# A change to a kernel

A Trainium2 kernel in raw Bass. Each change is traced through the code before it is run; then its result is given, and at the end why.

## The inputs

From the reference program:

~~~python
kernel_name = 'mk_seq_preln_d2_jaxref_r4_8d7461'
~~~

The reference program's inputs, by name, type and shape:

~~~text
L0_attn_X: float32 [8, 512, 256]
L0_attn_w_G: float32 [8, 4, 256]
L0_attn_b_G: float32 [8, 4]
L0_attn_w_K: float32 [8, 64, 256]
L0_attn_w_V: float32 [8, 64, 256]
L0_attn_w_Q: float32 [8, 64, 256]
L0_attn_w_O: float32 [512, 256]
L0_attn_init_K_rec: float32 [4, 32, 64]
L0_attn_init_V_rec: float32 [4, 32, 64]
L0_ffn_ln1_weight: float32 [256]
L0_ffn_ln1_bias: float32 [256]
L0_ffn_ln2_weight: float32 [256]
L0_ffn_ln2_bias: float32 [256]
L0_ffn_qkv_weight: float32 [384, 256]
L0_ffn_proj_weight: float32 [256, 256]
L0_ffn_router_weight: float32 [256, 8]
L0_ffn_moe_w1: float32 [8, 256, 512]
L0_ffn_moe_w2: float32 [8, 512, 256]
L1_attn_WQ: float32 [16, 16, 256]
L1_attn_WK: float32 [16, 16, 256]
L1_attn_WV: float32 [16, 16, 256]
L1_attn_WO: float32 [256, 256]
L1_attn_gamma: float32 [256]
L1_attn_beta: float32 [256]
L1_ffn_w_gate: int32 [768, 256]
L1_ffn_w_up: int32 [768, 256]
L1_ffn_w_down: int32 [256, 768]
~~~

## The kernel

This version passes the check below. Parts that the changes do not touch are left out, as marked.

~~~python
from contextlib import ExitStack
import numpy as np
import concourse.bass as bass
from concourse import mybir
F32 = mybir.dt.float32
BF16 = mybir.dt.bfloat16
I32 = mybir.dt.int32
U32 = mybir.dt.uint32
ALU = mybir.AluOpType
ACT = mybir.ActivationFunctionType
AX = mybir.AxisListType
P = 128
NB, T, D = 8, 512, 256
NT = NB * T // P
TS = T // P
KC = D // P
EPS = 1e-5
H0, E0, L0, DK = 8, 4, 32, 64
WIN = L0 + T
NH, NKV, HD = 16, 4, 16
QG = NH // NKV
QKVW = NKV * (QG + 2) * HD
NE, FE = 8, 512
# ... lines 24 to 29 left out
def bc(ap, shape):
    return ap.broadcast_to(shape)
class Chain:
    def __init__(self, eng, sem, base=0):
        self.eng, self.sem, self.base, self.n = eng, sem, base, 0
    def step(self, ins):
        self.n += 1
        ins.then_inc(self.sem, 1)
        self.eng.wait_ge(self.sem, self.base + self.n)
    def mark(self, ins):
        self.n += 1
        ins.then_inc(self.sem, 1)
        return self.n
    def after(self, n):
        self.eng.wait_ge(self.sem, self.base + n)
def pass_gate(k, eng):
    eng.sem_inc(k.gates_passed, 1)
class Kernel:
# ... lines 48 to 50 left out
    def sb(self, ctx, name, shape, dt=F32):
        return ctx.enter_context(self.nc.sbuf_tensor(name, shape, dt))
    def ps(self, ctx, name, shape, dt=F32):
        return ctx.enter_context(self.nc.psum_tensor(name, shape, dt))
    def sem(self, ctx, name):
        return ctx.enter_context(self.nc.semaphore(name))
def build(nc, a, out):
    k = Kernel(nc, a, out)
    with ExitStack() as ctx:
        k.X = k.sb(ctx, "X", [P, NT, D])
# ... lines 61 to 63 left out
        k.ident = k.sb(ctx, "ident", [P, P])
# ... lines 65 to 70 left out
        k.xT_dram = nc.dram_tensor("x_turned", (P, KC, NB * T), F32, kind="Internal").ap()
        k.y_dram = nc.dram_tensor("expert_out", (SLOTS + P, D), F32, kind="Internal").ap()
        with ExitStack() as c1:
            k.Rec = k.sb(c1, "Rec", [P, NB, WIN, E0])
# ... lines 75 to 96 left out
class RecurrenceWeights:
    def __init__(self, k, ctx):
        self.wg = k.sb(ctx, "wg", [P, KC, H0 * E0])
        self.bg = k.sb(ctx, "bg", [1, H0 * E0])
        self.wkv = k.sb(ctx, "wkv", [P, KC, H0 * P])
        self.ikv = k.sb(ctx, "ikv", [P, E0, L0])
        self.loaded = k.sem(ctx, "r_weights")
        self.a = k.a
    def load(self, sp):
        a = self.a
        sp.dma_start(self.wg[:, :, :], a["wg"].rearrange("(k p) n -> p k n", p=P)).then_inc(self.loaded, 16)
        sp.dma_start(self.bg[:, :], a["bg"]).then_inc(self.loaded, 16)
        sp.dma_start(self.wkv[:, :, :], a["wkv"].rearrange("(k p) n -> p k n", p=P)).then_inc(self.loaded, 16)
        sp.dma_start(self.ikv[:, :, :], a["ikv"]).then_inc(self.loaded, 16)
class WindowWeights:
# ... lines 112 to 127 stand in the diff
        parts = [k.sem(ctx, f"x_part{n}") for n in range(2)]
        const = k.sem(ctx, "const_loaded")
        stats = k.sem(ctx, "x_stats")
        ones_set = k.sem(ctx, "ones_set")
        block = ctx.enter_context(nc.Block())
        @block.sync
        def _(sp):
            for n in range(NB):
                sp.dma_start(k.X[:, n * TS:(n + 1) * TS, :],
                             a["x"][n * T:(n + 1) * T, :].rearrange("(i p) c -> p i c", p=P)
                             ).then_inc(parts[n // (NB // 2)], 16)
            sp.dma_start(k.ident[:, :], a["ident"]).then_inc(const, 16)
            following.load(sp)
# ... lines 141 to 146 left out
        def _(dve):
            for n in range(2):
                dve.wait_ge(parts[n], 64)
                for t in range(n * NT // 2, (n + 1) * NT // 2):
                    nc.vector.bn_stats(k.BST[:, t, :], k.X[:, t, :]).then_inc(stats, 1)
def stats_steps(nc, chain, bst, mean, var, tmp, ready):
    me, mo, ve, vo = bst[:, :, 1], bst[:, :, 4], bst[:, :, 2], bst[:, :, 5]
    m1 = chain.mark(nc.vector.tensor_tensor(mean, me, mo, ALU.add))
    m2 = chain.mark(nc.vector.tensor_tensor(tmp, me, mo, ALU.subtract))
# ... lines 156 to 162 left out
    nc.vector.tensor_scalar(var, var, 1.0 / D, EPS, ALU.mult, ALU.add).then_inc(ready, 1)
class RowStats:
# ... lines 165 to 169 left out
    def sums(self, dve):
# ... lines 171 to 179 left out
    def ready(self, eng, part):
        eng.wait_ge(self.k.ln_root, self.n * 2 + part + 1)
# ... lines 182 to 184 left out
def recurrence(k, w, following):
# ... lines 186 to 190 left out
    NV = len(summed_pairs)
    with ExitStack() as ctx:
        wg, bg, wkv, ikv, weights = w.wg, w.bg, w.wkv, w.ikv, w.loaded
# ... lines 194 to 214 left out
        rows = RowStats(k, ctx)
# ... lines 216 to 265 left out
            def step(i, u, has):
                if has(0):
                    head_sum(i * TS + u, u)
            stream(pool, step)
        @block.tensor
        def _(pe):
# ... lines 272 to 275 left out
            def turned(t, v):
                pe.wait_ge(t_evac, t + 1)
                pe.wait_ge(xn_ready, t + 1)
                for c in range(KC):
                    mm = pe.transpose(psT[:, c, :], XN[:, v % 2, c * P:(c + 1) * P], k.ident[:, :])
                mm.then_inc(t_ready, 1)
# ... lines 282 to 308 left out
            def step(i, u, has):
                g = i * TS + u
                if has(3):
                    turned(g + 3, (u + 3) % TS)
                if has(2):
                    gates(g + 2, (u + 2) % TS)
                if has(1):
                    keys_values(g + 1, (u + 1) % TS)
                if has(-1):
                    sums_turned(g - 1, (u - 1) % TS)
            stream(pe, step)
        @block.scalar
        def _(act):
# ... lines 322 to 325 left out
            def turned(t, v, i):
                act.wait_ge(t_ready, t + 3)
                act.wait_ge(kv_ready, t + 1)
                act.wait_ge(xt_stored[v], i * 16 + 16)
                nc.scalar.copy(XT[:, v, :, :], psT[:, :, :]).then_inc(t_evac, 1)
# ... lines 331 to 334 left out
            def gate(t, v, half):
# ... lines 336 to 341 left out
                for h in range(4 * half, 4 * half + 4):
                    for e in (EV, EV - 1)[:1 + half]:
                        place = h if e == EV else h + HH
                        ins = nc.scalar.activation(gated[:, v % 2, place, :], psKV[v % 2][half][:, h % 4, :], ACT.Copy,
# ... lines 346 to 354 left out
            def step(i, u, has):
                g = i * TS + u
                if has(0):
                    gate(g, u, 1)
                if has(3):
                    turned(g + 3, (u + 3) % TS, i + (u + 3) // TS)
                if has(2):
                    exponential(g + 2, (u + 2) % TS)
                if has(-1):
                    sums_turned(g - 1, (u - 1) % TS, i)
                if has(0):
                    gate(g, u, 0)
            stream(act, step)
        @block.vector
        def _(dve):
            dve.sem_inc(g_gate, 4)
            dve.sem_inc(acc_step, 2 * NV)
# ... lines 372 to 374 left out
            dve.wait_ge(weights, 64)
            def normed(t, v):
                dve.wait_ge(t_ready, t + 1)
                normalise(k, XN[:, v % 2, :], t).then_inc(xn_ready, 1)
            GATE_PARTS = 5
            def gates(t, v, part):
                if part > 0:
                    dve.wait_ge(gate_step, t * 4 + part)
# ... lines 383 to 386 left out
                elif part == 1:
                    nc.vector.reciprocal(G[:, v, :], G[:, v, :]).then_inc(gate_step, 1)
# ... lines 389 to 392 left out
                elif part == 3:
                    nc.vector.tensor_scalar(A[:, v, :], A[:, v, :], 1.0, -1.0, ALU.min, ALU.mult).then_inc(gate_step, 1)
                else:
                    nc.vector.tensor_scalar(A[:, v, :], A[:, v, :], 1.0, None, ALU.add).then_inc(g_gate, 1)
            def head_sum(t, v, gates_after):
# ... lines 398 to 400 left out
                for n, (h, e) in enumerate(summed_pairs):
# ... lines 402 to 405 left out
                    if h == 0:
                        ins = nc.vector.tensor_scalar(acc[:, v % 2, e, :], kv, g, None, ALU.mult)
                    else:
                        dve.wait_ge(acc_step, t * NV + (summed_pairs.index((h - 1, e)) + 1 + 2 * NV))
                        ins = nc.vector.scalar_tensor_tensor(acc[:, v % 2, e, :], kv, g, acc[:, v % 2, e, :],
                                                             ALU.mult, ALU.add)
                    ins.then_inc(acc_step, 1)
                    if gates_after and n % 4 == 3:
                        gates(t + 1, (v + 1) % TS, n // 4)
            def scan(i):
# ... lines 416 to 422 left out
                for e in range(E0):
                    n = nc.vector.tensor_tensor_scan(k.Rec[:, bass.ds(i, 1), L0:WIN, e].rearrange("p a t -> p (a t)"),
                                                     AT[:, e, :], gT[:, e, :], 0.0, ALU.mult, ALU.add)
                n.then_inc(scan_done, 1)
            def step(i, u, has):
                g = i * TS + u
                if isinstance(g, int) and g == 0:
                    rows.ready(dve, 1)
                if has(4):
                    normed(g + 4, u)
                if has(0):
                    head_sum(g, u, has(1))
                elif has(1):
                    for part in range(GATE_PARTS):
                        gates(g + 1, (u + 1) % TS, part)
                if u == 0 and has(-1):
                    scan(i - 1)
            stream(dve, step)
def window_attention(k, w):
    nc, a = k.nc, k.a
# ... lines 443 to 491 stand in the diff
            def __init__(self, j, s, lag):
                w = s - lag
# ... lines 494 to 499 stand in the diff
            return At(j, s, lag)
# ... lines 501 to 691 stand in the diff
    with ExitStack() as ctx:
        wqkv = k.sb(ctx, "wqkv", [P, KC, QKVW])
        lnw, lnb = k.sb(ctx, "ln1w", [P, KC]), k.sb(ctx, "ln1b", [P, KC])
        bst = k.sb(ctx, "p_bst", [P, TS, 6])
        mean, var = k.sb(ctx, "p_mean", [P, TS]), k.sb(ctx, "p_var", [P, TS])
        tmp, rstd = k.sb(ctx, "p_tmp", [P, TS]), k.sb(ctx, "p_rstd", [P, TS])
        XN = k.sb(ctx, "p_XN", [P, TS, D])
        XT = k.sb(ctx, "p_XT", [P, KC, T])
        psT = [k.ps(ctx, f"p_psT{c}", [P, T]) for c in range(KC)]
        psQ = [k.ps(ctx, f"p_psQ{s}", [P, QKVW]) for s in range(4)]
        weights = k.sem(ctx, "p_weights")
# ... lines 703 to 705 left out
        rows = RowStats(k, ctx)
        block = ctx.enter_context(nc.Block())
        @block.sync
        def _(sp):
            sp.dma_start(wqkv[:, :, :], a["qkv1"].rearrange("(k p) n -> p k n", p=P)).then_inc(weights, 16)
            sp.dma_start(lnw[:, :], a["ln1w"]).then_inc(weights, 16)
            sp.dma_start(lnb[:, :], a["ln1b"]).then_inc(weights, 16)
# ... lines 713 to 719 left out
        def _(dve):
            NST = TS * 2 + 6
            rows.sums(dve)
            rows.ready(dve, 1)
            with dve.Fori(0, NB) as i:
# ... lines 725 to 735 left out
                for u in range(TS):
                    hs = k.HS[:, bass.ds(i * TS + u, 1), :].rearrange("p a c -> p (a c)")
                    nc.vector.tensor_scalar(XN[:, u, :], hs, mean[:, u:u + 1], rstd[:, u:u + 1],
                                            ALU.subtract, ALU.mult).then_inc(xn_ready, 1)
                assert ch.n == NST
        @block.tensor
        def _(pe):
            pe.sem_inc(t_ready, 1)
            pe.sem_inc(q_ready, 4)
            pe.wait_ge(weights, 48)
# ... lines 746 to 760 left out
        def _(act):
            act.sem_inc(t_evac, 2)
            act.sem_inc(q_evac, 4)
            act.wait_ge(weights, 48)
# ... lines 765 to 774 left out
def position_attention(k):
    nc, a = k.nc, k.a
    S = NB
# ... lines 778 to 786 left out
    with ExitStack() as ctx:
# ... lines 788 to 792 left out
        mx = k.sb(ctx, "a_mx", [P, S, NH])
# ... lines 794 to 806 left out
        weights, steps = k.sem(ctx, "a_weights"), k.sem(ctx, "a_steps")
        s_made, s_summed = k.sem(ctx, "a_s_made"), k.sem(ctx, "a_s_summed")
        sub_ready, exp_ready, p_ready = k.sem(ctx, "a_sub"), k.sem(ctx, "a_exp"), k.sem(ctx, "a_p")
# ... lines 810 to 817 left out
        def turns(eng, turn):
            turn(0, True, False, False)
            turn(1, True, True, False)
            with eng.Fori(2, TS) as i:
                turn(i, True, True, True)
            turn(TS, False, True, True)
            turn(TS + 1, False, False, True)
# ... lines 825 to 843 left out
        def _(pool):
            def turn(i, entering, leaving, last):
                for m in range(NU + 3):
                    if entering and m < NU:
# ... lines 848 to 850 left out
                        for t in range(t0, t1):
                            ins = score_product(nc.gpsimd, prodS[:, m % 3, t - t0, :], i, s, t)
                        ins.then_inc(s_made, 1)
                    n = m - 3
                    if leaving and n >= 0:
# ... lines 856 to 860 left out
                        for t in range(t0, t1):
                            ins = value_product(nc.gpsimd, prodV[:, n % 3, t - t0, :], i - 1, s, t)
# ... lines 863 to 865 left out
        def _(pe):
# ... lines 867 to 883 left out
            def project(j, s):
                pe.wait_ge(a_evac, j * S + s + 1 + 2)
                pe.wait_ge(h_added, j * S + s + 1)
                for c in range(KC):
                    mm = pe.matmul(psH[s % 2][:, :], AT[:, s % 2, c, :], wp[:, c, :], start=(c == 0), stop=(c == KC - 1))
                mm.then_inc(h_ready, 1)
            def turned(j, s):
                pe.wait_ge(xn_ready, j * S + s + 1)
                pe.wait_ge(t_evac, (j * S + s) * KC + KC)
                for c in range(KC):
                    mm = pe.transpose(psT[s % 2][:, c, :], XN[:, s % 4, c * P:(c + 1) * P], k.ident[:, :])
                mm.then_inc(t_ready, 1)
# ... lines 896 to 903 left out
            def turn(i, entering, leaving, last):
                for s in range(S + 4):
                    if leaving and s < S:
                        attended(i - 1, s)
                    if leaving and 1 <= s <= S:
                        project(i - 1, s - 1)
                    if last and 3 <= s < S + 3:
                        turned(i - 2, s - 3)
                    if last and s >= 4:
                        logits(i - 2, s - 4)
            turns(pe, turn)
        @block.scalar
        def _(act):
# ... lines 917 to 920 left out
            def turn(i, entering, leaving, last):
# ... lines 922 to 947 left out
        def _(dve):
# ... lines 949 to 964 left out
            def own_value(j, n):
# ... lines 966 to 968 left out
                for t in range(t0, t1):
                    ins = value_product(nc.vector, ownV[:, n, t - t0, :], j, s, t)
# ... lines 971 to 978 left out
            def add(j, s, ch):
                dve.wait_ge(h_ready, j * S + s + 1 + 2)
                hs = k.HS[:, bass.ds(j + s * TS, 1), :].rearrange("p a c -> p (a c)")
                ch.step(nc.vector.tensor_tensor(hs, hs, psH[s % 2][:, :], ALU.add))
                pass_gate(k, dve)
                nc.vector.bn_stats(k.BST[:, bass.ds(j + s * TS, 1), :].rearrange("p a c -> p (a c)"), hs).then_inc(h_added, 1)
# ... lines 985 to 991 left out
            def normed(j, s):
                dve.wait_ge(t_ready, j * S + s + 1)
                hs = k.HS[:, bass.ds(j + s * TS, 1), :].rearrange("p a c -> p (a c)")
                nc.vector.tensor_scalar(XN[:, s % 4, :], hs, mean[:, s:s + 1], rstd[:, s:s + 1],
                                        ALU.subtract, ALU.mult).then_inc(xn_ready, 1)
# ... lines 997 to 999 left out
            def turn(i, entering, leaving, last):
# ... lines 1001 to 1040 left out
def route(k, following):
    nc, a = k.nc, k.a
    with ExitStack() as ctx:
        before = k.sb(ctx, "before", [P, P])
# ... lines 1045 to 1049 left out
        both = k.sb(ctx, "both", [P, NT, NE])
        seen = k.sb(ctx, "seen", [P, NT, NE])
# ... lines 1052 to 1059 left out
        weights, steps = k.sem(ctx, "o_weights"), k.sem(ctx, "o_steps")
        d_ready, d_exp = k.sem(ctx, "o_d_ready"), k.sem(ctx, "o_d_exp")
        m_ready, r_ready = k.sem(ctx, "o_m_ready"), k.sem(ctx, "o_r_ready")
        row_ready, free = k.sem(ctx, "o_row_ready"), k.sem(ctx, "o_row_free")
        sent = [k.sem(ctx, f"o_sent{s}") for s in range(2)]
        rows = RowStats(k, ctx)
# ... lines 1066 to 1169 left out
        psY = [k.ps(ctx, f"e_psY{s}", [P, 2, D]) for s in range(2)]
# ... lines 1171 to 1174 left out
        x_ready, x_evac = k.sem(ctx, "e_x_ready"), k.sem(ctx, "e_x_evac")
        h_ready, h_done = k.sem(ctx, "e_h_ready"), k.sem(ctx, "e_h_done")
        y_ready, y_evac = k.sem(ctx, "e_y_ready"), k.sem(ctx, "e_y_evac")
# ... lines 1178 to 1197 left out
            def turn(i, c):
                pe.wait_ge(x_loaded[c % 2], i * (16 * N // 2) + 16 * (c // 2 + 1))
                pe.wait_ge(x_evac, (i * N + c) * 2 + 2)
                for j in range(2):
                    for kc in range(KC):
                        mm = pe.transpose(psX[:, kc, j * P:(j + 1) * P], XE[:, c % 2, j, kc * P:(kc + 1) * P], k.ident[:, :])
                mm.then_inc(x_ready, 1)
# ... lines 1205 to 1283 left out
        self.wo = k.sb(ctx, "n_wo", [P, KC, D])
# ... lines 1285 to 1289 left out
        self.loaded = k.sem(ctx, "n_weights")
# ... lines 1291 to 1305 left out
def retention(k, w):
    nc, a = k.nc, k.a
    with ExitStack() as ctx:
        wqkv, wo, gam, bet = w.wqkv, w.wo, w.gam, w.bet
        rotC, rotS, causal, carry, group = w.rotC, w.rotS, w.causal, w.carry, w.group
        weights = w.loaded
# ... lines 1312 to 1322 left out
        V = k.sb(ctx, "n_V", [P, 2, D])
        Vpar = [k.sb(ctx, f"Vpar{par}", [P, 2, D]) for par in range(2)]
        KT = k.sb(ctx, "n_KT", [P, 2, KC, P])
        QT = k.sb(ctx, "n_QT", [P, KC, P])
# ... lines 1327 to 1331 left out
        R = k.sb(ctx, "n_R", [P, 2, KC, P])
# ... lines 1333 to 1335 left out
        RN = k.sb(ctx, "n_RN", [P, KC, P])
        RT = k.sb(ctx, "n_RT", [P, KC, P])
# ... lines 1338 to 1342 left out
        psS = [k.ps(ctx, f"n_psS{s}", [P, KC, 2, P]) for s in range(2)]
# ... lines 1344 to 1346 left out
        sq_ready, m_ready, m_root = k.sem(ctx, "n_sq_ready"), k.sem(ctx, "n_m_ready"), k.sem(ctx, "n_m_root")
# ... lines 1348 to 1350 left out
        x_ready, x_evac = k.sem(ctx, "n_x_ready"), k.sem(ctx, "n_x_evac")
        s_ready, s_masked = k.sem(ctx, "n_s_ready"), k.sem(ctx, "n_s_masked")
        r_ready, r_read = k.sem(ctx, "n_r_ready"), k.sem(ctx, "n_r_read")
        st_ready, st_done = k.sem(ctx, "n_st_ready"), k.sem(ctx, "n_st_done")
        z_ready, z_added = k.sem(ctx, "n_z_ready"), k.sem(ctx, "n_z_added")
# ... lines 1356 to 1379 left out
        def _(pe):
# ... lines 1381 to 1390 left out
            def project(g, s):
                pe.wait_ge(xt_evac, g + 2)
                pe.wait_ge(rot_done, g + 1)
                for c in range(KC):
                    mm = pe.matmul(psQK[:, :], XT[:, c, :], wqkv[:, c, 0:2 * D], start=(c == 0), stop=(c == KC - 1))
                mm.then_inc(qk_ready, 1)
                pe.wait_ge(v_evac, g + 1)
                pe.wait_ge(z_added, g + 1)
                for c in range(KC):
                    mm = pe.matmul(psV[:, :], XT[:, c, :], wqkv[:, c, 2 * D:], start=(c == 0), stop=(c == KC - 1))
                mm.then_inc(v_ready, 1)
# ... lines 1402 to 1428 left out
            def from_chunk(g, s, half):
                u = (s - 1) % TS
                pe.wait_ge(s_masked, g * 4 + 2 * half + 2 + 2)
                for r in (2 * half, 2 * half + 1):
                    for c in range(KC):
                        for par in range(2):
                            h = (c * 4 + r) * 2
                            mm = pe.matmul(psR[32 * r:32 * r + 32, c, :], Vpar[par][:, u % 2, h * DH:(h + 2) * DH],
                                           ST[:, r, c, par, :], start=False, stop=(r == 3 and c == 1 and par == 1),
                                           skip_group_check=True)
# ... lines 1439 to 1480 left out
        def _(act):
# ... lines 1482 to 1497 left out
            def values(g, s):
                act.wait_ge(v_ready, g + 1)
                nc.scalar.copy(V[:, s % 2, :], psV[:, :])
                for par in range(2):
                    def side(x):
                        return x.rearrange("p (g h d) -> p g h d", h=2, d=DH)[:, :, par, :]
                    ins = nc.scalar.copy(side(Vpar[par][:, s % 2, :]), side(psV[:, :]))
                ins.then_inc(v_evac, 1)
# ... lines 1506 to 1513 left out
            def scaled(g):
                act.wait_ge(rn_ready, g + 1 + 2)
                for c in range(KC):
                    ins = nc.scalar.activation(RT[:, c, :], RN[:, c, :], ACT.Identity, bias=bet[:, c:c + 1],
# ... lines 1518 to 1540 left out
        def _(pool):
# ... lines 1542 to 1560 left out
            def rotated(g, s):
# ... lines 1562 to 1565 left out
                for par in range(2):
# ... lines 1567 to 1569 left out
                    ins = nc.gpsimd.tensor_tensor(dst, side(m1[:, D:]), side(m2[:, D:]), ALU.add)
                ins.then_inc(rot_ready, 1)
            def step(i, s, has):
                g, entering, attending, leaving = i * TS + s, has(0), has(-1), has(-2)
                if has(2):
                    gathered(g + 2, s % 2, i)
                if entering:
                    rotated(g, s)
                if attending:
                    squared(g - 1, s)
            stream(pool, step)
        @block.vector
        def _(dve):
# ... lines 1583 to 1602 left out
            def arrived(g, x, pair):
                ch = Chain(dve, arrive_step, g * 3)
                X = k.X[:, bass.ds(g, 1), :].rearrange("p a c -> p (a c)")
# ... lines 1606 to 1623 left out
            def rotate(g, s):
# ... lines 1625 to 1627 left out
                for x in range(2):
                    def lane(y, z):
                        return y.rearrange("p (n two) -> p n two", two=2)[:, :, z]
                    ins = nc.vector.tensor_tensor(lane(m2[:, :], x), lane(psQK[:, :], 1 - x), lane(rotS[:, s, :], x), ALU.mult)
                ins.then_inc(rot_done, 1)
            def mask(g, half):
# ... lines 1634 to 1656 left out
            def add(g):
                ch = Chain(dve, add_step, g)
                dve.wait_ge(z_ready, g + 1)
                x = k.X[:, bass.ds(g, 1), :].rearrange("p a c -> p (a c)")
                bst = k.BST[:, bass.ds(g, 1), :].rearrange("p a c -> p (a c)")
                ch.step(nc.vector.tensor_tensor(x, x, psV[:, :], ALU.add))
                pass_gate(k, dve)
                nc.vector.bn_stats(bst, x).then_inc(z_added, 1)
# ... lines 1665 to 1683 left out
def swiglu(k):
    nc, a = k.nc, k.a
    M = FF // P
    with ExitStack() as ctx:
# ... lines 1688 to 1696 left out
        psY = [k.ps(ctx, f"f_psY{s}", [P, D]) for s in range(2)]
        casts = k.sem(ctx, "f_casts")
        xn_ready, t_ready, t_evac = k.sem(ctx, "f_xn_ready"), k.sem(ctx, "f_t_ready"), k.sem(ctx, "f_t_evac")
        g_ready, g_done, u_done = k.sem(ctx, "f_g_ready"), k.sem(ctx, "f_g_done"), k.sem(ctx, "f_u_done")
        y_ready, y_added = k.sem(ctx, "f_y_ready"), k.sem(ctx, "f_y_added")
        rows = RowStats(k, ctx)
# ... lines 1703 to 1705 left out
        def _(pe):
            pe.sem_inc(t_ready, 1)
            pe.sem_inc(y_ready, 4)
            def turn(i):
                pe.wait_ge(t_evac, i * 2 + 2)
                for u in range(TS):
                    pe.wait_ge(xn_ready, i * TS + u + 1)
                    for c in range(KC):
                        mm = pe.transpose(psT[c][:, u * P:(u + 1) * P], XN[:, u, c * P:(c + 1) * P], k.ident[:, :])
                mm.then_inc(t_ready, 1)
# ... lines 1716 to 1727 left out
            def down(i):
                pe.wait_ge(casts, 2)
                pe.wait_ge(u_done, i * M + M + 2)
                for u in range(TS):
# ... lines 1732 to 1734 left out
                    mm.then_inc(y_ready, 1)
# ... lines 1736 to 1743 left out
        def _(act):
            act.sem_inc(t_evac, 2)
            act.sem_inc(g_done, 2)
            def turned(i):
                act.wait_ge(t_ready, i + 2)
                for c in range(KC):
                    nc.scalar.copy(XT[:, c, :], psT[c][:, :]).then_inc(t_evac, 1)
# ... lines 1751 to 1761 left out
        def _(sp):
            with sp.Fori(0, NB) as i:
                sp.wait_ge(y_added, i * TS + TS + 2)
                sp.dma_start(k.out[bass.ds(i * T, T), :].rearrange("(j p) c -> p j c", p=P),
                             k.X[:, bass.ds(i * TS, TS), :]).then_inc(k.stored, 16)
            sp.wait_ge(k.stored, 16 * NB)
        @block.vector
        def _(dve):
# ... lines 1770 to 1773 left out
            nc.vector.tensor_copy(wgu[:, :, :].rearrange("p k n -> p (k n)"), k.ffn_raw[:, 0:n1]).then_inc(casts, 1)
            def normed(i):
                dve.wait_ge(t_ready, i + 1)
                for u in range(TS):
                    normalise(k, XN[:, u, :], i * TS + u).then_inc(xn_ready, 1)
            def hidden(i):
                for m in range(M):
                    dve.wait_ge(g_ready, (i * M + m) * 2 + 2)
                    dve.wait_ge(g_done, i * M + m + 1 + 2)
                    dve.wait_ge(y_ready, i * TS + TS)
                    nc.vector.scalar_tensor_tensor(HT[:, m, :], psU[m % 2][:, :], QSCALE, SG[:, m % 2, :],
                                                   ALU.mult, ALU.mult).then_inc(u_done, 1)
            def add(i):
                for u in range(TS):
                    dve.wait_ge(y_ready, i * TS + u + 1 + 4)
                    x = k.X[:, bass.ds(i * TS + u, 1), :].rearrange("p a c -> p (a c)")
                    nc.vector.scalar_tensor_tensor(x, psY[u % 2][:, :], QSCALE, x, ALU.mult, ALU.add).then_inc(y_added, 1)
            rows.ready(dve, 0)
            normed(0)
            nc.vector.tensor_copy(wd[:, :, :].rearrange("p m n -> p (m n)"), k.ffn_raw[:, n1:]).then_inc(casts, 1)
            rows.ready(dve, 1)
            with dve.Fori(1, NB) as i:
                normed(i)
# ... lines 1797 to 1801 left out
        def _(pool):
            rows.roots(pool)
def lay_out(x):
    f = np.ascontiguousarray
    c = {}
    c["x"] = f(x["L0_attn_X"]).reshape(NB * T, D)
    c["wg"] = f(x["L0_attn_w_G"].reshape(H0 * E0, D).T)
    c["bg"] = f(x["L0_attn_b_G"].reshape(1, H0 * E0))
    c["wkv"] = f(np.concatenate([x["L0_attn_w_K"], x["L0_attn_w_V"]], axis=1).reshape(H0 * P, D).T)
    c["wq"] = f(x["L0_attn_w_Q"].reshape(H0 * DK, D).T)
    c["wo"] = f(x["L0_attn_w_O"].reshape(2, 4, DK, D).transpose(1, 0, 2, 3)).reshape(H0 * DK, D)
# ... lines 1813 to 1821 stand in the diff
    c["router"] = f(x["L0_ffn_router_weight"])
    c["ln1w"], c["ln1b"] = col(x["L0_ffn_ln1_weight"]), col(x["L0_ffn_ln1_bias"])
    c["ln2w"], c["ln2b"] = col(x["L0_ffn_ln2_weight"]), col(x["L0_ffn_ln2_bias"])
    c["w1"], c["w2"] = f(x["L0_ffn_moe_w1"]), f(x["L0_ffn_moe_w2"])
    c["before"] = np.triu(np.ones((P, P), np.float32), 1)
    c["iota8"] = f(np.tile(np.arange(NE, dtype=np.float32), (P, 1)))
    flat = lambda w: w.reshape(D, D)
    c["wqkv1"] = f(np.concatenate([flat(x["L1_attn_WQ"]), flat(x["L1_attn_WK"]), flat(x["L1_attn_WV"])]).T)
    c["wo1"] = f(x["L1_attn_WO"])
    c["gamma"], c["beta"] = col(x["L1_attn_gamma"]), col(x["L1_attn_beta"])
    c["rotC"], c["rotS"], c["carry"] = decay_tables()
    c["group"] = np.kron(np.eye(P // DH), np.full((DH, DH), 1.0 / DH)).astype(np.float32)
    c["causal"] = np.triu(np.ones((P, P), np.float32))
    c["wgu"] = f(np.concatenate([x["L1_ffn_w_gate"], x["L1_ffn_w_up"]]).T)
    c["wd"] = f(x["L1_ffn_w_down"].T)
    return c
def decay_tables():
    freq = (10.0 ** (-4.0 * (np.arange(0, DH, 2, dtype=np.float32) / np.float32(DH)))).astype(np.float32)
    angle = (np.arange(T, dtype=np.float32)[:, None] * freq[None, :]).astype(np.float64)
    gamma = 1.0 - 2.0 ** (-5.0 - np.arange(H1, dtype=np.float64))
    i = np.arange(P, dtype=np.float64)
    both = np.stack([gamma[None, :] ** i[:, None], gamma[None, :] ** -i[:, None]], axis=1)
# ... lines 1844 to 1868 left out
~~~

## The check

Each version is built for the chip and then run in the instruction-level simulator with its race detector on. The run must end, and the outputs must be finite and agree with the reference within bounds. A version can fail by a data race, a semaphore race, a deadlock, NaN or inf, wrong values, a read of memory that it has not written, or a refusal by the build. The simulator fills memory that was never written with NaN and refuses most reads of bytes that still belong to an earlier tile.

## Change 1, to the kernel above

~~~diff
--- before.py
+++ after.py
@@ -112,16 +112,14 @@
     def __init__(self, k, ctx):
         self.wq = k.sb(ctx, "wq", [P, KC, H0 * DK])
         self.wo = k.sb(ctx, "wo", [P, 4, D])
-        self.mask_f = k.sb(ctx, "mask_f", [32, E0 * 2 * L0])
-        self.sel_f = k.sb(ctx, "sel_f", [32, P])
+        self.window_mask = k.sb(ctx, "window_mask", [P, E0 * 2 * L0])
         self.loaded = k.sem(ctx, "w_weights")
         self.a = k.a
     def load(self, sp):
         a = self.a
         sp.dma_start(self.wq[:, :, :], a["wq"].rearrange("(k p) n -> p k n", p=P)).then_inc(self.loaded, 16)
         sp.dma_start(self.wo[:, :, :], a["wo"].rearrange("(k p) n -> p k n", p=P)).then_inc(self.loaded, 16)
-        sp.dma_start(self.mask_f[:, :], a["mask"]).then_inc(self.loaded, 16)
-        sp.dma_start(self.sel_f[:, :], a["sel"]).then_inc(self.loaded, 16)
+        sp.dma_start(self.window_mask[DK:P, :], a["mask"]).then_inc(self.loaded, 16)
 def setup(k, following):
     nc, a = k.nc, k.a
     with ExitStack() as ctx:
@@ -443,49 +441,50 @@
     QB = 32
     NQ = T // QB
     KW = 2 * L0
-    NG = (NQ + 1 + 3) // 4
-    MADE = 4 + NG
     SP2 = 2 * NQ
-    at = {1: 0, 4: 1, 7: 2, 10: 3, 11: 4, 12: 5, 13: 6, 14: 7, 15: 8}
+    NV = (NQ + 1 + 3) // 4
+    made_at = {1: ("Q", 0), 2: ("Q", 1), 4: ("V", 0), 5: ("Q", 2), 6: ("Q", 3), 7: ("V", 1), 8: ("V", 2),
+               9: ("Q", 4), 10: ("Q", 5), 11: ("V", 3), 12: ("V", 4), 13: ("Q", 6), 14: ("Q", 7)}
+    order = [made_at[q] for q in sorted(made_at)]
+    MADE = len(order)
+    assert MADE == 8 + NV
+    LAST_V = order.index(("V", NV - 1))
     scale = 1.0 / 8.0
     with ExitStack() as ctx:
-        wq, wo, mask_f, sel_f, weights = w.wq, w.wo, w.mask_f, w.sel_f, w.loaded
-        mask = k.sb(ctx, "mask", [QB, E0 * KW], BF16)
-        sel = k.sb(ctx, "sel", [QB, P], BF16)
+        wq, wo, window_mask, weights = w.wq, w.wo, w.window_mask, w.loaded
         R = k.sb(ctx, "R", [P, WIN, E0])
         XS = k.sb(ctx, "XS", [P, KC, T])
-        QT = [k.sb(ctx, f"QT{r}", [DK, 2, NQ, 4, QB]) for r in range(2)]
+        QT = [k.sb(ctx, f"QT{r}", [P, 2, NQ, 4, QB]) for r in range(2)]
         V = [k.sb(ctx, f"V{r}", [P, NQ + 1, DK]) for r in range(2)]
         mx = k.sb(ctx, "mx", [P, 2, 2])
         nm = k.sb(ctx, "nm", [P, 2, 2])
         sums = k.sb(ctx, "sums", [P, 4, 2])
         rs = k.sb(ctx, "rs", [P, 2, 2])
-        probs = k.sb(ctx, "probs", [P, 2, 2, E0 * KW])
+        probs = k.sb(ctx, "probs", [P, 4, 2, E0 * KW])
         PT = k.sb(ctx, "PT", [P, 2, 2, 2, P])
-        Y = k.sb(ctx, "Y", [P, 2, 2, DK])
         YT = k.sb(ctx, "YT", [P, 4, T])
         psS = [k.ps(ctx, f"psS{s}", [P, 2, E0 * KW]) for s in range(2)]
         psP = [k.ps(ctx, f"psP{s}", [P, 2, 2, P]) for s in range(2)]
-        psO = k.ps(ctx, "psO", [P, 2, DK])
-        psY = k.ps(ctx, "psY", [P, 4, QB])
-        psZ = k.ps(ctx, "psZ", [P, D])
-        psB = k.ps(ctx, "psB", [P, T])
-        casts = k.sem(ctx, "w_casts")
-        r_ready, x_ready = k.sem(ctx, "w_r_ready"), k.sem(ctx, "w_x_ready")
+        psO = [k.ps(ctx, f"psO{s}", [P, 512]) for s in range(2)]
+        psZ = k.ps(ctx, "psZ", [P, 512])
+        psB = k.ps(ctx, "psB", [P, 512])
+        r_ready, x_ready, masked = k.sem(ctx, "w_r_ready"), k.sem(ctx, "w_x_ready"), k.sem(ctx, "w_masked")
+        sel_loaded = k.sem(ctx, "w_sel_loaded")
         b_ready, b_evac = k.sem(ctx, "w_b_ready"), k.sem(ctx, "w_b_evac")
-        s_ready, m_ready, e_done = k.sem(ctx, "w_s_ready"), k.sem(ctx, "w_m_ready"), k.sem(ctx, "w_e_done")
+        s_ready, mx_done, m_ready = k.sem(ctx, "w_s_ready"), k.sem(ctx, "w_mx_done"), k.sem(ctx, "w_m_ready")
+        e_done, rs_done, n_done = k.sem(ctx, "w_e_done"), k.sem(ctx, "w_rs_done"), k.sem(ctx, "w_n_done")
         p_ready, p_evac = k.sem(ctx, "w_p_ready"), k.sem(ctx, "w_p_evac")
-        o_ready, o_evac = k.sem(ctx, "w_o_ready"), k.sem(ctx, "w_o_evac")
-        y_ready, y_evac = k.sem(ctx, "w_y_ready"), k.sem(ctx, "w_y_evac")
-        z_ready, z_added = k.sem(ctx, "w_z_ready"), k.sem(ctx, "w_z_added")
-        dstep = k.sem(ctx, "w_dstep")
+        o_ready, y_evac = k.sem(ctx, "w_o_ready"), k.sem(ctx, "w_y_evac")
+        z_ready, x_added, z_added = k.sem(ctx, "w_z_ready"), k.sem(ctx, "w_x_added"), k.sem(ctx, "w_z_added")
         block = ctx.enter_context(nc.Block())
         def turns(eng, step, ends):
             for s in range(SP2):
                 step(0, s, s)
-            with eng.Fori(1, NB // 2) as j:
+            with eng.Fori(1, NB // 2 - 1) as j:
                 for s in range(SP2):
                     step(j, s, SP2)
+            for s in range(SP2):
+                step(NB // 2 - 1, s, SP2)
             for s in range(ends):
                 step(NB // 2, s, -1)
         class At:
@@ -494,6 +493,7 @@
                 self.g = j * SP2 + w
                 self.r, self.q = (w % SP2) // NQ, w % NQ
                 self.t = j * 2 + w // NQ
+                self.following = not (isinstance(self.t, int) and self.t == NB - 1)
         def lagging(j, s, late, lag):
             if late >= 0 and lag > late or late < 0 and lag <= s:
                 return None
@@ -501,191 +501,192 @@
         @block.sync
         def _(sp):
             sp.dma_start(XS[:, :, :], k.xT_dram[:, :, 0:T]).then_inc(x_ready, 16)
+            for r in range(2):
+                sp.dma_start(QT[r][DK:P, :, :, :, :].rearrange("p g b h t -> p (g b h t)"), a["sel"]).then_inc(sel_loaded, 16)
             with sp.Fori(1, NB) as t:
-                sp.wait_ge(b_ready, t * MADE - MADE + 4)
+                sp.wait_ge(b_ready, t * MADE)
                 sp.dma_start(XS[:, :, :], k.xT_dram[:, :, bass.ds(t * T, T)]).then_inc(x_ready, 16)
-            sp.wait_ge(b_ready, NB * MADE - MADE + 4)
-            sp.dma_start(XS[:, :, :], k.xT_dram[:, :, (NB - 1) * T:]).then_inc(x_ready, 16)
         @block.gpsimd
         def _(pool):
             def fetch(t):
                 nc.gpsimd.tensor_copy(R[:, :, :].rearrange("p t e -> p (t e)"),
                                       k.Rec[:, bass.ds(t, 1), :, :].rearrange("p a t e -> p (a t e)")).then_inc(r_ready, 1)
+            def cover(t):
+                rows = k.Rec[DK:P, bass.ds(t, 1), :, :].rearrange("p a t e -> p (a t e)")
+                whole = WIN // KW * KW * E0
+                nc.gpsimd.tensor_copy(rows[:, 0:whole].rearrange("p (n c) -> p n c", c=KW * E0),
+                                      bc(window_mask[DK:P, :].unsqueeze(1), [P - DK, WIN // KW, KW * E0]))
+                nc.gpsimd.tensor_copy(rows[:, whole:], window_mask[DK:P, 0:WIN * E0 - whole]).then_inc(masked, 1)
+            pool.wait_ge(weights, 48)
             fetch(0)
+            pool.wait_ge(r_ready, 1)
+            cover(0)
             with pool.Fori(1, NB) as t:
-                pool.wait_ge(b_ready, t * MADE)
+                pool.wait_ge(b_ready, t * MADE + (LAST_V + 1 - MADE))
+                pool.wait_ge(masked, t)
                 pass_gate(k, pool)
                 fetch(t)
-            pool.wait_ge(b_ready, NB * MADE)
-            fetch(NB - 1)
+                pool.wait_ge(r_ready, t + 1)
+                pass_gate(k, pool)
+                cover(t)
         @block.tensor
         def _(pe):
-            pe.sem_inc(p_ready, 2)
+            pe.sem_inc(p_ready, 4)
             pe.sem_inc(o_ready, 2)
-            pe.sem_inc(y_ready, 2)
             pe.sem_inc(z_ready, 4)
-            pe.wait_ge(weights, 64)
-            pe.wait_ge(casts, 2)
-            def make(t, r, n):
+            pe.wait_ge(weights, 48)
+            pe.wait_ge(sel_loaded, 32)
+            def make(t, n):
+                what, part = order[n]
                 pe.wait_ge(b_evac, t * MADE + n + 1)
-                if n < 4:
+                if what == "Q":
                     pe.wait_ge(x_ready, t * 16 + 16)
+                    pair, half = part // 2, part % 2
                     for c in range(KC):
-                        mm = pe.matmul(psB[:, :], wq[:, c, n * P:(n + 1) * P], XS[:, c, :],
-                                       start=(c == 0), stop=(c == KC - 1))
+                        mm = pe.matmul(psB[:, 0:T // 2], wq[:, c, pair * P:(pair + 1) * P],
+                                       XS[:, c, half * (T // 2):(half + 1) * (T // 2)], start=(c == 0), stop=(c == KC - 1))
                 else:
-                    if n == 4:
-                        pe.wait_ge(r_ready, t + 1)
-                    for q in range(4 * (n - 4), min(4 * (n - 4) + 4, NQ + 1)):
+                    pe.wait_ge(r_ready, t + 1)
+                    for q in range(4 * part, min(4 * part + 4, NQ + 1)):
                         mm = pe.transpose(psB[:, q % 4 * P:(q % 4 + 1) * P],
                                           R[:, q * QB:(q + 1) * QB, :].rearrange("d t e -> d (t e)"), k.ident[:, :])
                 mm.then_inc(b_ready, 1)
             def scores(b):
                 if b.q == 0:
-                    pe.wait_ge(b_evac, b.t * MADE + 4 + 1)
+                    pe.wait_ge(b_evac, b.t * MADE + MADE + 1)
+                    pe.wait_ge(masked, b.t + 1)
                 pe.wait_ge(e_done, b.g * 2 + 2)
                 pass_gate(k, pe)
                 for hg in range(2):
-                    o = psS[b.q % 2][:, hg, :]
-                    pe.matmul(o, QT[b.r][:, hg, b.q, :, :].rearrange("d h t -> d (h t)"),
-                              k.Rec[0:DK, bass.ds(b.t, 1), b.q * QB:b.q * QB + KW, :].rearrange("d a t e -> d (a t e)"),
-                              start=(hg == 0), stop=False, skip_group_check=True)
-                    mm = pe.matmul(o, sel[:, :], mask[:, :], start=False, stop=(hg == 1), skip_group_check=True)
+                    mm = pe.matmul(psS[b.q % 2][:, hg, :], QT[b.r][:, hg, b.q, :, :].rearrange("d h t -> d (h t)"),
+                                   k.Rec[:, bass.ds(b.t, 1), b.q * QB:b.q * QB + KW, :].rearrange("d a t e -> d (a t e)"),
+                                   start=(hg == 0), stop=(hg == 1), skip_group_check=True)
                 mm.then_inc(s_ready, 1)
             def transposes(b):
-                pe.wait_ge(e_done, b.g * 2 + 2 + 4)
+                pe.wait_ge(n_done, b.g + 1)
                 pe.wait_ge(p_evac, b.g + 1)
                 for hg in range(2):
                     for kt in range(2):
-                        mm = pe.transpose(psP[b.q % 2][:, hg, kt, :], probs[:, b.q % 2, hg, kt * P:(kt + 1) * P], k.ident[:, :])
+                        mm = pe.transpose(psP[b.q % 2][:, hg, kt, :], probs[:, b.q % 4, hg, kt * P:(kt + 1) * P], k.ident[:, :])
                 mm.then_inc(p_ready, 1)
             def values(b):
-                if b.q == 0:
-                    pe.wait_ge(b_evac, b.t * MADE + MADE + 1)
                 pe.wait_ge(p_evac, b.g + 1 + 2)
-                pe.wait_ge(o_evac, b.g + 1)
-                for hg in range(2):
-                    for kt in range(2):
-                        mm = pe.matmul(psO[:, hg, :], PT[:, b.q % 2, hg, kt, :], V[b.r][:, b.q + kt, :],
-                                       start=(hg == 0 and kt == 0), stop=(hg == 1 and kt == 1), skip_group_check=True)
+                pe.wait_ge(y_evac, b.g + 1)
+                for kt in range(2):
+                    for hg in range(2):
+                        mm = pe.matmul(psO[b.q % 2][hg * DK:(hg + 1) * DK, 0:P], V[b.r][:, b.q + kt, :], PT[:, b.q % 2, hg, kt, :],
+                                       start=(kt == 0), stop=(kt == 1), skip_group_check=True)
                 mm.then_inc(o_ready, 1)
-            def turn(b):
-                pe.wait_ge(o_evac, b.g + 1 + 1)
-                pe.wait_ge(y_evac, b.g + 1)
-                pe.transpose(psY[:, :, :], Y[:, b.q % 2, :, :].rearrange("p g d -> p (g d)"),
-                             k.ident[:, :]).then_inc(y_ready, 1)
-            def project(b):
+            def project(b, half):
                 u = b.q // 4
-                pe.wait_ge(y_evac, b.g + 1 + 1)
-                pe.wait_ge(z_added, b.t * TS + u + 1)
-                for c in range(4):
-                    mm = pe.matmul(psZ[:, :], YT[:, c, u * P:(u + 1) * P], wo[:, c, :], start=(c == 0), stop=(c == 3))
-                mm.then_inc(z_ready, 1)
+                if half == 0:
+                    pe.wait_ge(y_evac, b.g + 1 + 2)
+                    pe.wait_ge(z_added, b.t * TS + u + 1)
+                for c in (2 * half, 2 * half + 1):
+                    mm = pe.matmul(psZ[:, 0:D], YT[:, c, u * P:(u + 1) * P], wo[:, c, :], start=(c == 0), stop=(c == 3))
+                if half == 1:
+                    mm.then_inc(z_ready, 1)
             def step(j, s, late):
                 if late >= 0:
                     b = At(j, s, 0)
                     scores(b)
-                if b1 := lagging(j, s, late, 1):
-                    transposes(b1)
                 if b2 := lagging(j, s, late, 2):
-                    values(b2)
+                    transposes(b2)
                 if b3 := lagging(j, s, late, 3):
-                    turn(b3)
+                    values(b3)
                 b4 = lagging(j, s, late, 4)
                 if b4 and b4.q % 4 == 3:
-                    project(b4)
-                if late >= 0 and b.q in at:
-                    make(b.t + 1, 1 - b.r, at[b.q])
+                    project(b4, 0)
+                b5 = lagging(j, s, late, 5)
+                if b5 and b5.q % 4 == 3:
+                    project(b5, 1)
+                if late >= 0 and b.q in made_at and b.following:
+                    make(b.t + 1, order.index(made_at[b.q]))
             for n in range(MADE):
-                make(0, 0, n)
+                make(0, n)
             turns(pe, step, 5)
         @block.scalar
         def _(act):
             act.sem_inc(b_evac, 1)
             act.sem_inc(e_done, 4)
-            act.sem_inc(y_evac, 1)
+            act.sem_inc(y_evac, 2)
             def made(t, r, n):
+                what, part = order[n]
                 act.wait_ge(b_ready, t * MADE + n + 1)
-                if n < 4:
+                if what == "Q":
+                    pair, half = part // 2, part % 2
+                    blocks = slice(half * (NQ // 2), (half + 1) * (NQ // 2))
                     for x in range(2):
-                        ins = nc.scalar.copy(QT[r][:, n // 2, :, 2 * n % 4 + x, :],
-                                             psB[x * DK:(x + 1) * DK, :].rearrange("d (b t) -> d b t", b=NQ))
+                        ins = nc.scalar.copy(QT[r][0:DK, pair // 2, blocks, 2 * pair % 4 + x, :],
+                                             psB[x * DK:(x + 1) * DK, 0:T // 2].rearrange("d (b t) -> d b t", b=NQ // 2))
                 else:
-                    g = n - 4
-                    w = min(4, NQ + 1 - 4 * g)
-                    ins = nc.scalar.copy(V[r][:, 4 * g:4 * g + w, :],
+                    w = min(4, NQ + 1 - 4 * part)
+                    ins = nc.scalar.copy(V[r][:, 4 * part:4 * part + w, :],
                                          psB[:, 0:w * P].rearrange("p (w c) -> p w c", c=P)[:, :, DK:P])
                 ins.then_inc(b_evac, 1)
             def exponentials(b):
                 act.wait_ge(m_ready, b.g + 1)
                 act.wait_ge(p_ready, b.g + 1)
                 for hg in range(2):
-                    nc.scalar.activation(probs[:, b.q % 2, hg, :], psS[b.q % 2][:, hg, :], ACT.Exp,
+                    nc.scalar.activation(probs[:, b.q % 4, hg, :], psS[b.q % 2][:, hg, :], ACT.Exp,
                                          bias=nm[:, b.q % 2, hg:hg + 1], scale=scale,
                                          accum_out=sums[:, b.q % 4, hg:hg + 1]).then_inc(e_done, 1)
             def turned(b):
-                act.wait_ge(y_ready, b.g + 1 + 2)
+                act.wait_ge(o_ready, b.g + 1 + 2)
                 act.wait_ge(z_ready, b.t * TS + b.q // 4 + 1)
-                nc.scalar.copy(YT[:, :, b.q * QB:(b.q + 1) * QB], psY[:, :, :]).then_inc(y_evac, 1)
+                nc.scalar.copy(YT[:, :, b.q * QB:(b.q + 1) * QB],
+                               psO[b.q % 2][:, 0:P].rearrange("p (h t) -> p h t", h=4)).then_inc(y_evac, 1)
             def step(j, s, late):
                 if late >= 0:
                     b = At(j, s, 0)
                     exponentials(b)
                 if b3 := lagging(j, s, late, 3):
                     turned(b3)
-                if late >= 0 and b.q in at:
-                    made(b.t + 1, 1 - b.r, at[b.q])
+                if late >= 0 and b.q in made_at and b.following:
+                    made(b.t + 1, 1 - b.r, order.index(made_at[b.q]))
             for n in range(MADE):
                 made(0, 0, n)
-            turns(act, step, 4)
+            turns(act, step, 3)
         @block.vector
         def _(dve):
-            dve.wait_ge(weights, 64)
-            nc.vector.tensor_copy(mask[:, :], mask_f[:, :]).then_inc(casts, 1)
-            nc.vector.tensor_copy(sel[:, :], sel_f[:, :]).then_inc(casts, 1)
             dve.sem_inc(p_evac, 2)
-            dve.sem_inc(o_evac, 1)
             dve.sem_inc(z_added, 1)
-            def maxima(b, ch):
+            def maxima(b):
                 dve.wait_ge(s_ready, b.g + 1)
                 dve.wait_ge(e_done, b.g * 2 + 2)
-                ch.step(nc.vector.tensor_reduce(mx[:, b.q % 2, :], psS[b.q % 2][:, :, :], AX.X, ALU.max))
+                nc.vector.tensor_reduce(mx[:, b.q % 2, :], psS[b.q % 2][:, :, :], AX.X, ALU.max).then_inc(mx_done, 1)
+                dve.wait_ge(mx_done, b.g + 1)
                 nc.vector.tensor_scalar(nm[:, b.q % 2, :], mx[:, b.q % 2, :], -scale, None, ALU.mult).then_inc(m_ready, 1)
+            def normed(b):
+                dve.wait_ge(e_done, b.g * 2 + 2 + 4)
+                nc.vector.reciprocal(rs[:, b.q % 2, :], sums[:, b.q % 4, :]).then_inc(rs_done, 1)
+                dve.wait_ge(rs_done, b.g + 1)
+                for hg in range(2):
+                    ins = nc.vector.tensor_scalar(probs[:, b.q % 4, hg, :], probs[:, b.q % 4, hg, :],
+                                                  rs[:, b.q % 2, hg:hg + 1], None, ALU.mult)
+                ins.then_inc(n_done, 1)
             def turned(b):
-                dve.wait_ge(p_ready, b.g + 1 + 2)
+                dve.wait_ge(p_ready, b.g + 1 + 4)
                 dve.wait_ge(o_ready, b.g + 1)
                 nc.vector.tensor_copy(PT[:, b.q % 2, :, :, :], psP[b.q % 2][:, :, :, :]).then_inc(p_evac, 1)
-            def divided(b, ch):
-                ch.step(nc.vector.reciprocal(rs[:, b.q % 2, :], sums[:, b.q % 4, :]))
-                dve.wait_ge(o_ready, b.g + 1 + 2)
-                dve.wait_ge(y_ready, b.g + 1)
-                nc.vector.tensor_tensor(Y[:, b.q % 2, :, :], psO[:, :, :], bc(rs[:, b.q % 2, :].unsqueeze(2), [P, 2, DK]),
-                                        ALU.mult).then_inc(o_evac, 1)
-            def add(b, ch):
+            def add(b):
                 n = b.t * TS + b.q // 4
                 dve.wait_ge(z_ready, n + 1 + 4)
                 x = k.X[:, bass.ds(n, 1), :].rearrange("p a c -> p (a c)")
-                ch.step(nc.vector.tensor_tensor(x, x, psZ[:, :], ALU.add))
+                nc.vector.tensor_tensor(x, x, psZ[:, 0:D], ALU.add).then_inc(x_added, 1)
+                dve.wait_ge(x_added, n + 1)
                 pass_gate(k, dve)
                 nc.vector.bn_stats(k.BST[:, bass.ds(n, 1), :].rearrange("p a c -> p (a c)"), x).then_inc(z_added, 1)
-            chains = {}
             def step(j, s, late):
-                if s == 0:
-                    done = chains[0].n if chains else 0
-                    NST = SP2 * 2 + 2 * TS
-                    chains[len(chains)] = Chain(dve, dstep, (j - 1) * NST + done if chains else 0)
-                ch = chains[len(chains) - 1]
                 if late >= 0:
-                    maxima(At(j, s, 0), ch)
+                    maxima(At(j, s, 0))
                 if b1 := lagging(j, s, late, 1):
-                    turned(b1)
+                    normed(b1)
                 if b2 := lagging(j, s, late, 2):
-                    divided(b2, ch)
-                b5 = lagging(j, s, late, 5)
-                if b5 and b5.q % 4 == 3:
-                    add(b5, ch)
-                if s == SP2 - 1 and len(chains) == 2:
-                    assert ch.n == SP2 * 2 + 2 * TS
+                    turned(b2)
+                b6 = lagging(j, s, late, 6)
+                if b6 and b6.q % 4 == 3:
+                    add(b6)
             turns(dve, step, 6)
 def position_qkv(k):
     nc, a = k.nc, k.a
@@ -1813,9 +1814,14 @@
     c["ikv"] = f(np.concatenate([x["L0_attn_init_K_rec"], x["L0_attn_init_V_rec"]], axis=2).transpose(2, 0, 1))
     c["ident"] = np.eye(P, dtype=np.float32)
     q, s = np.arange(32)[:, None], np.arange(64)[None, :]
-    seen = (s > q) & (s <= q + L0)
+    at = np.concatenate([np.broadcast_to(s, (32, 64)), np.broadcast_to((s - L0) % 64, (32, 64))])
+    q = np.concatenate([q, q])
+    seen = (at > q) & (at <= q + L0)
     c["mask"] = f(np.repeat(np.where(seen, 0.0, NEG).astype(np.float32), E0, axis=1))
-    c["sel"] = f(np.tile(np.eye(32, dtype=np.float32), (1, 4)))
+    sel = np.zeros((2, 32, 2, T // 64, 2, 4, 32), np.float32)
+    for odd in range(2):
+        sel[odd, :, :, :, odd, :, :] = np.eye(32, dtype=np.float32)[:, None, None, None, :]
+    c["sel"] = f(sel.reshape(64, -1))
     col = lambda v: f(v.reshape(KC, P).T)
     c["qkv1"] = f(x["L0_ffn_qkv_weight"].T)
     c["proj"] = f(x["L0_ffn_proj_weight"].T)
~~~

### Trace

1. The diff, hunk by hunk.
 - WindowWeights: `mask_f` and `sel_f` become `window_mask` [P, 256], rows 64..127 loaded; `weights` totals 48.
 - Tables: `made_at`/`order`, MADE, LAST_V.
 - Allocation: QT grows to 128 partitions, probs to 4 slots, Y goes; PSUM is psS×2, psP×2, psO×2, psZ, psB; semaphores change.
 - `turns` peels the last pair; `following` is added.
 - sync loads sel into QT rows 64..127; pool gains `cover`; PE, ACT and DVE steps are rewritten.
 - lay_out: new mask and sel.

2. Tables. NQ=16, so NV=(16+1+3)//4=5. `made_at` has 13 keys (8 Q, 5 V), so MADE=13 and the assert holds. The order is Q0 Q1 V0 Q2 Q3 V1 V2 Q4 Q5 V3 V4 Q6 Q7, and LAST_V=10.

3. Space. PSUM: psS is 2·256·4=2 KiB, psP 2·2·128·4=2 KiB, and the others 512·4: 8 banks of 8. SBUF per partition: probs +4096, Y −1024, mask and sel −768, weights −512; growth is 1792 bytes. The whole sum cannot be formed because allocations are left out.

4. Is the mask arithmetic right? Rec row position p=32q+s carries mask column p%64. For even q that is s, and rows 0..31 hold `at`=s. For odd q it is (32+s)%64, and rows 32..63 hold `at`=(c−32)%64=s. `sel[odd,...,odd,...]` puts eye on rows 32·odd for blocks of that parity; its shape is (32,2,8,4,32), and the reshape gives 64×4096, equal to QT's 2·16·4·32. The contraction over 128 rows adds exactly one mask row to the 64-row score. WIN=544: whole=8·256=2048, rest 128 columns, the mask's first 32 positions, and 512%64=0. The values agree.

5. Who writes the new rows? QT rows 64..127: two DMAs on `sel_loaded`, and PE waits for 32, their full total. QT rows 0..63: ACT. `window_mask[DK:P]`: the pool waits `weights` 48, three loads of 16. Rows 0..63 of it are never read.

6. `cover(t)` overwrites the V rows of Rec. Could fetch(t) still be reading them? `pool.wait_ge(r_ready, t + 1)` stands between. Could R be overwritten early? t=1 waits b_ready 11, t=7 waits 89=6·13+11: V4 of tile t−1 is complete. Could scores read Rec before the mask? At q=0 PE waits `masked` t+1. Each Q7 core copies its own 16 partitions on both sides, so the Skill's warning about different cores does not bite.

7. XS. Load t waits b_ready t·13: 13, 52 for t=4, 91 at the end; all Q makes of tile t−1 are done. Make waits x_ready t·16+16, and the next load is issued only after that, so increments cannot mix.

8. QT and V reuse. Tile t's makes write the other buffer. Q0 comes at q=1, after PE's scores of the previous tile. V0 comes at q=4; the last values of the previous tile run at q=2 on PE. The Trainium skill states that matmuls complete in program order, so b_ready covers these reads. psB: make waits b_evac t·13+n+1 with preset 1, so make n finds n earlier evacuations. Scores at q=0 wait t·13+14, all 13.

9. Slots for block g, presets removed.
 - psS: `e_done` 2g+2 less 4 means exp(g−2) is done.
 - probs[4]: exp waits p_ready g+1−4=g−3, transposes(g−4) done; those waited n_done g−3, so the sums were read too.
 - psP: p_evac g−1, turned(g−2) done.
 - PT: o_ready g−1, values(g−2) done.
 - psO: y_evac g−1, ACT's turned(g−2) done.
 - psZ: z_added leaves n, so add(n−1) is done.
 - YT: z_ready less 4 gives the previous tile's same u, counted only after half 1 of `project`.
 At g=0 every wait is met by its preset; at g=127 counts reach 128 plus preset.

10. Same-engine hazards on DVE. mx to nm has `mx_done`; rs to probs has `rs_done`; add to bn_stats has `x_added`. Does reciprocal(g) overwrite rs slot g%2 while normed(g−2) reads it? At step g, turned(g−2) waited p_ready for transposes(g−2), which waited n_done g−1; normed(g) is at step g+1. Closed. n_done sits on the second tensor_scalar; VectorE is strict FIFO and drains after each op, so the first is finished. The in-place tensor_scalar has exactly coincident operands, so the half-and-half port mode reads each element before its own write.

11. Accumulation flags. scores: start only on hg=0 clears the bank; hg=1 finds its bits clear and overwrites. values: start on kt=0 for partitions 0..63 and then 64..127. Does the second start clear the first group's bits? The skill's zero region is bank × written quadrants; 64 columns are two quadrants each, so they are disjoint. The output starts at 64, a legal column tile. psZ: halves 0 and 1 are a step apart; everything between goes to other banks, and psB then gets only the V transposes at q=7 and q=11 (project 0 at q=3,7,11,15).

12. Orientation of psO. out = V.T @ PT gives d × (h t), with hg on partition halves. wo rows are ordered h·128+g·64+d, so `YT[:, h, ...]` with partition g·64+d matches wo chunk h.

13. Can it hang? In step s PE runs scores(s), transposes(s−2), values(s−3), project(s−4,0), project(s−5,1), make. transposes(s−2) needs DVE normed at step s−1; values(s−3) needs DVE turned at s−1; project(s−4) needs ACT turned at s−1. ACT turned(s−3) needs PE step s, add(s−6) needs PE step s−1. ACT's exp(s) needs maxima(s), then scores(s), before PE needs anything later from ACT. make needs the previous evacuation only. Cover(t) follows V4 of tile t−1 (from t=2 on at q=12 of tile t−2) and needs no scores of tiles t−1 and t. No cycle appears.

14. Ends. The loop covers j=1..2 and j=3 is peeled with integer t=6,7, so `following` is false only at t=7. PE ends=5 reaches project(…,1) of q=15 at s=4; ACT ends=3 reaches turned at s=2; DVE ends=6 reaches the last add at s=5. b_ready finishes at 104, x_ready at 128, masked at 8: no wait exceeds these.

15. Weighing. No fault was found. The riskiest new access is the in-place overwrite of Rec's V rows, closed by the `r_ready` wait before `cover` and the `masked` wait before scores. The remaining risk is in lines left out, such as the declaration of the sel and mask shapes. The forecast is a pass.

Verdict before the run: it passes the check (chance of passing: 85 in 100).

### Result

The version passed the check. It also gave the right result on a Trainium2 chip.

## Why change 1 passed

A near version failed with a data race:

~~~text
RaceCondition: Serialization hazard (Pool instruction with Q7 core 0 reading SBUF partitions 64-79 then Pool instruction with Q7 core 4 reading SBUF partitions 64-79): the earlier instruction is Pool instruction #117 and engine Pool is only synchronized with Pool instructions through #115 when the current instruction issues; two Q7 cores both reading, or both writing, the same 16 SBUF partitions at the same time can corrupt data and hang the Pool engine (seen on trn2 hardware). Make the Pool engine wait for the earlier instruction's completion before it issues the current one.
Earlier instruction:
[cut]
~~~

From that version to this one:

~~~diff
--- before.py
+++ after.py
@@ -524,4 +524,5 @@
             with pool.Fori(1, NB) as t:
                 pool.wait_ge(b_ready, t * MADE + (LAST_V + 1 - MADE))
+                pool.wait_ge(masked, t)
                 pass_gate(k, pool)
                 fetch(t)
~~~

The rule comes from the message: two Q7 cores must not read, or write, the same 16 SBUF partitions at once. `cover` works on `k.Rec[DK:P, ...]` and `window_mask[DK:P, ...]`, which start at partition 64, so core 0 serves 64-79. `fetch` copies `k.Rec[:, ...]` from partition 0, so core 4 serves 64-79. The two run in turn on Pool.

Two waits separate them. From `fetch(t)` to `cover(t)` it is `pool.wait_ge(r_ready, t + 1)`. From `cover(t-1)` to `fetch(t)` it is `pool.wait_ge(masked, t)`: after t covers `masked` stands at t, so at t=1 the first cover must be finished. `masked` is raised by the second copy of `cover`; each core does the first earlier.

The near version lacked only that `masked` wait. The `b_ready` wait left there concerns PE's reads of R and says nothing of `cover(t-1)`. The message names core 0 reading 64-79, then core 4 reading 64-79. In this Pool block only the copies of `cover` start at partition 64 and only `fetch` starts at 0, so the pair is a copy of `cover` followed by `fetch`, though the names behind #115 and #117 are not printed. The bytes differ (`window_mask`, then `k.Rec`); sharing partitions suffices. The passing run and the chip result show the ordered form works.

The trace in hindsight. The forecast was right, but the riskiest place was passed over on a false ground. Step 6 is false: "Each Q7 core copies its own 16 partitions on both sides, so the Skill's warning about different cores does not bite." `cover` starts at partition 64, so its core 0 takes 64-79, which core 4 takes in `fetch`. The step did use the `r_ready` wait, though for bytes, and never used `pool.wait_ge(masked, t)` on the Pool side.

Step 13 is false where it says "make needs the previous evacuation only": `make` also waits `x_ready` or `r_ready`, but the loads and fetches behind these need only makes and covers of earlier tiles, so still no cycle appears. Step 9's closing "counts reach 128 plus preset" is too broad: `e_done` rises twice per block and reaches 256 plus preset, and `z_ready` and `z_added` reach 32 plus preset. The other numbers hold on recount, among them 1792 bytes, MADE=13, `b_ready` 11 and 89, and the final 104. Step 3 could not form the whole SBUF total and step 15 left the declared shapes of `sel` and `mask` open, both for left-out lines; the built, passing run settles them.

To carry over. When a change puts Pool instructions with different start partitions next to each other, work out which Q7 core serves each 16 partitions in both, and look for a completion wait in each direction of the loop, even where the buffers differ.
